# A change to a kernel

A Trainium2 kernel in raw Bass. Each change is traced through the code before it is run; then its result is given, and at the end why.

## The inputs

From the reference program:

~~~python
kernel_name = 'mk_conv_seq_d2_conv_nhwc64_0f0246'
~~~

The reference program's inputs, by name, type and shape:

~~~text
x: float32 [8, 256, 256, 64]
L0_conv_qkv_w: float32 [192, 64]
L0_conv_qkv_b: float32 [192]
L0_conv_proj_w: float32 [64, 64]
L0_conv_proj_b: float32 [64]
L0_conv_logit_scale: float32 [4, 1, 1]
L0_conv_cpb_w1: float32 [512, 2]
L0_conv_cpb_b1: float32 [512]
L0_conv_cpb_w2: float32 [4, 512]
L0_conv_norm1_g: float32 [64]
L0_conv_norm1_b: float32 [64]
L0_conv_norm2_g: float32 [64]
L0_conv_norm2_b: float32 [64]
L0_conv_fc1_w: float32 [256, 64]
L0_conv_fc1_b: float32 [256]
L0_conv_fc2_w: float32 [64, 256]
L0_conv_fc2_b: float32 [64]
L1_conv_w_real: float32 [64, 128, 128]
L1_conv_w_imag: float32 [64, 128, 128]
~~~

## The kernel

This version passes the check below. Parts that the changes do not touch are left out, as marked.

~~~python
from collections import namedtuple
from contextlib import ExitStack
import numpy as np
import concourse.bass as bass
from concourse import mybir
F32 = mybir.dt.float32
ALU = mybir.AluOpType
ACT = mybir.ActivationFunctionType
AX = mybir.AxisListType
P = 128
C = 64
HEADS, HD = 4, 16
WIN = 4
N = WIN * WIN
HID = 256
ROWS = 16
# ... lines 17 to 24 stand in the diff
MODES = 128
T = 256
# ... lines 27 to 29 left out
Group = namedtuple("Group", "base off")
# ... lines 31 to 63 left out
def swin_then_fourier(nc, x, qkv_wt, qkv_b, v_b, proj_wt, proj_b, logit_scale, cpb_w1t, cpb_b1, cpb_w2t,
                      n1g, n1b, n2g, n2b, fc1_wt, fc1_b, fc2_wt, fc2_b, w_real, w_imag,
                      coords, pick, parity, mean, dft, inverse, average, out, y, mix):
    B, H, W, _ = x.shape
    NS = B * H // ROWS
    G = NS * GPS
    BL1, NCH = out.shape[0], C
    HALF = W // 2
    xr = x.rearrange("b h w c -> (b h) w c")
    yr = y.rearrange("b h c w -> (b h) c w")
    with ExitStack() as ctx:
        def sb(name, cols):
            return ctx.enter_context(nc.sbuf_tensor(name, [P, cols], F32))
        def sem(name):
            return ctx.enter_context(nc.semaphore(name))
        ps = ctx.enter_context(nc.psum_tensor("ps", [P, 8, 512], F32))
        arena = sb("arena", 2 * T * C)
        used = [0]
        def carve(cols):
            a = used[0]
            used[0] += cols
            assert used[0] <= 2 * T * C
            return arena[:, a:a + cols]
        ident, ones = carve(P), carve(P)
        wqkv, bqkv = carve(3 * C), carve(3 * C)
        w1 = carve(HID)
        b1 = carve(2)
        w2 = carve(2 * C).rearrange("p (k n) -> p k n", k=2)
        wp = carve(C)
        wpe = carve(2 * C).rearrange("p (e n) -> p e n", e=2)
        wpb = carve(P)
# ... lines 95 to 101 stand in the diff
        relt = [carve(2 * N).rearrange("p (q m) -> p q m", q=2) for _ in range(2)]
        picks = carve(N * P).rearrange("p (m q) -> p m q", m=N)
        cw1, cco = carve(512), carve(RELS)
        cb1 = carve(4)
        cw2 = carve(4 * HEADS).rearrange("p (k h) -> p k h", k=4)
# ... lines 107 to 158 stand in the diff
        xT_sb, squared, logged, rooted, exped, oT_sb = (
            sem(n) for n in ("xT_sb", "squared", "logged", "rooted", "exped", "oT_sb"))
# ... lines 161 to 175 stand in the diff
        m_out = [sem(f"m_out{i}") for i in range(NB)]
        ch_in = [sem(f"ch_in{i}") for i in range(NB)]
        o_ps, o_act, o_dve, rows_out = sem("o_ps"), sem("o_act"), sem("o_dve"), sem("rows_out")
        def there(g):
            return not isinstance(g.base, int) or 0 <= g.base + g.off < G
        def need(eng, s, g, per=1):
            if there(g):
                assert isinstance(g.base, int) or PEEL + g.off >= 0
                eng.wait_ge(s, g.base * per + (g.off + 1) * per)
        def need_norms(eng, s, g, h):
            if there(g) or there(h):
                eng.wait_ge(s, h.base + (h.off + 3))
        def after(eng, *users):
            for s, g in users:
                if there(g):
                    need(eng, s, g)
                    return
        def settled(eng):
            eng.sem_inc(passed, 1)
        def before(g, n=1):
            return Group(g.base, g.off - n)
        def ring(g, n):
            return (g.off + (g.base if isinstance(g.base, int) else 0)) % n
# ... lines 199 to 206 left out
        def ago(s, k):
            return [Group(s, k - d) for d in range(LAG + 2)]
# ... lines 209 to 211 left out
        def _(sp):
# ... lines 213 to 258 left out
                for j in range(2):
                    mix_store(c2 - 1, j)
# ... lines 261 to 297 stand in the diff
                sp.wait_ge(m_out[j], 16 * (NCH // 2))
            def channel_in(b, cq, j, before):
                if before is not None:
# ... lines 301 to 307 stand in the diff
                    channel_in(b, 0, j, b * NCH + j + 1 - NB if b else None)
                with sp.Fori(1, NCH // NB) as cq:
                    for j in range(NB):
                        channel_in(b, cq, j, cq * NB + (b * NCH + j + 1 - NB))
        @block.tensor
        def _(pe):
            mm = pe.matmul
# ... lines 315 to 319 left out
            for k in range(4):
                ins = mm(tr[0:RELS, 0:HEADS], hid[:, k, :], cw2[:, k, :], start=(k == 0), stop=(k == 3))
            ins.then_inc(made, 1)
            pe.wait_ge(set_up, 8)
            for m in range(N):
                ins = mm(acc[:, 0:N * HEADS].rearrange("p (m h) -> p m h", h=HEADS)[:, m, :], picks[0:RELS, m, :],
                         table[0:RELS, :], start=True, stop=True)
            ins.then_inc(made, 1)
            pe.wait_ge(wts, 8)
# ... lines 329 to 334 stand in the diff
                    pe.wait_ge(v_sb, c2 * 2 + (j - 1))
                mm(mmb[j], wri[j][:, 0:P], dftm[:, 0:512], start=True, stop=False)
                mm(mmb[j], wri[j][:, P:2 * P], dftm[:, 512:1024], start=False, stop=True).then_inc(v_ps, 1)
            def mix_step2(c2, j, first):
# ... lines 339 to 341 left out
                for k in range(2):
                    for r in range(2):
                        ins = mm(ps[:, j, k * T:(k + 1) * T], vri[j][:, r * T + k * P:r * T + (k + 1) * P],
# ... lines 345 to 350 left out
            with pe.Fori(1, NCH // 2) as c2:
                for j in range(2):
                    mix_step(c2, j, False)
                for j in range(2):
# ... lines 355 to 441 stand in the diff
                                b = 1 - a
                                ins = mm(V1[b * C:b * C + C, :], ones[a * C:a * C + C, a * C:a * C + C],
                                         sq1x[a * C:a * C + C, :], start=True, stop=True, tile_position=(a * C, b * C))
                        if there(h):
                            for a in range(2):
                                ins = mm(V2[a * C:a * C + C, :], ones[a * C:a * C + C, a * C:a * C + C],
                                         sq2[a * C:a * C + C, :], start=True, stop=True, tile_position=(a * C, a * C))
                        ins.then_inc(var_ps, 1)
                def first_layer(g, kk, M, done):
# ... lines 451 to 461 stand in the diff
                    if there(g):
                        if kk == 0:
                            need(pe, gelu0, g)
                            need(pe, dn2_sb, before(g))
                        else:
                            need(pe, gelu1, g)
                        for a in range(2):
# ... lines 469 to 487 stand in the diff
                    pe.wait_ge(o_dve if j % 2 else o_act, cq * (NB // 2) + (b * (NCH // 2) + j // 2 + 1 - NB // 2))
                for k in range(2):
                    for r in range(2):
                        ins = mm(ps[:, j, k * T:(k + 1) * T], amat[j][:, r * T + k * P:r * T + (k + 1) * P],
# ... lines 492 to 500 left out
        def _(act):
# ... lines 502 to 513 left out
                mix_step(0, j, True)
            with act.Fori(1, NCH // 2) as c2:
# ... lines 516 to 534 stand in the diff
                        f(lss, ssc[ring(g, 2)], ACT.Ln, scale=LNUP).then_inc(logged, 1)
                def root_norm(g):
# ... lines 537 to 542 left out
                def exponent(g):
                    if there(g):
                        need(act, shifted, g)
# ... lines 546 to 555 stand in the diff
                        need(act, sq1x_in, before(g), 32)
                        f(sq1, D1, ACT.Square, bias=be1).then_inc(sq1_sb, 1)
# ... lines 558 to 564 stand in the diff
                        need_norms(act, var_ps, g, h)
                        k = slice(0 if there(g) else 1, 2 if there(h) else 1)
                        f(l12[:, k, :], VV[:, k, :], ACT.Ln, bias=eps).then_inc(l12_sb, 1)
                def root_norms(g, h):
                    if there(g) or there(h):
# ... lines 570 to 573 left out
                        f(r12[:, k, :], l12[:, k, :], ACT.Exp, scale=-0.5).then_inc(r12_sb, 1)
                def gelu(g, kk, M, ready, free, done):
                    if there(g):
# ... lines 577 to 595 stand in the diff
                act.wait_ge(o_ps, cq * NB + (b * NCH + j + 1))
                f(orow[:, :, :, bass.ds(cq * NB + j, 1)].rearrange("p k n c -> p (k n) c"),
                  ps[:, j, :].unsqueeze(2), ACT.Copy).then_inc(o_act, 1)
# ... lines 599 to 615 left out
        def _(dve):
# ... lines 617 to 648 left out
            for e in range(2):
                tt(relb[:, :, :, e], relt[0], relt[1], ALU.add).then_inc(set_up, 1)
            ts(scale, scale, float(np.float32(np.log(100.0))), None, ALU.min).then_inc(set_up, 1)
            dve.wait_ge(made, 7)
# ... lines 653 to 658 stand in the diff
                dve.wait_ge(m_ps, c2 * 2 + j + 1)
                if not first:
# ... lines 661 to 663 left out
                mix_step(0, j, True)
            with dve.Fori(1, NCH // 2) as c2:
# ... lines 666 to 681 stand in the diff
                        dve.tensor_reduce(ss, sq.rearrange("p (n d) -> p n d", d=HD), AX.X, ALU.add).then_inc(summed, 1)
                def clamp(g):
                    if there(g):
                        need(dve, summed, g)
                        need(dve, logged, before(g, 2))
                        ts(ssc[ring(g, 2)], ss, 1e-24, None, ALU.max).then_inc(clamped, 1)
                def turn_k(g):
# ... lines 689 to 695 stand in the diff
                        need(dve, S_ps, before(g))
                        dve.transpose(qT.rearrange("p s q n -> p (s q n)"), qe).then_inc(qT_sb, 1)
# ... lines 698 to 705 stand in the diff
                        need(dve, biased, g)
                        need(dve, shifted, before(g))
                        dve.tensor_reduce(mx.rearrange("p (n e) -> p n e", e=2), prob[ring(g, 2)].rearrange("p (n m e) -> p n e m", m=N, e=2), AX.X, ALU.max)\
                            .then_inc(maxed, 1)
                def sum_prob(g):
                    if there(g):
                        need(dve, exped, g)
                        dve.tensor_reduce(sm.rearrange("p (n e) -> p n e", e=2), prob[ring(g, 2)].rearrange("p (n m e) -> p n e m", m=N, e=2), AX.X, ALU.add)\
                            .then_inc(prob_sum, 1)
                def invert(g):
                    if there(g):
                        need(dve, prob_sum, g)
                        need(dve, probs, before(g))
                        dve.reciprocal(rs, sm).then_inc(prob_rec, 1)
# ... lines 720 to 765 stand in the diff
                                ps[:, j, :].unsqueeze(2)).then_inc(o_dve, 1)
            for i in range(2):
# ... lines 768 to 775 left out
        def _(pool):
            tt = pool.tensor_tensor
            pool.memset(ident, 0.0).then_inc(made_id, 1)
            pool.wait_ge(made_id, 1)
# ... lines 780 to 804 stand in the diff
                        need(pool, rooted, g)
                        r = rn[ring(g, 2)][:, 0]
                        tt(r, r, scale.unsqueeze(1).to_broadcast([P, SLOTS, HEADS]), ALU.mult).then_inc(scaled, 1)
                def norm_k(g):
                    if there(g):
# ... lines 810 to 816 stand in the diff
                    if there(g):
# ... lines 818 to 824 stand in the diff
                    if there(g):
                        need(pool, maxed, g)
                        pr = prob[ring(g, 2)].rearrange("p (n m e) -> p n m e", m=N, e=2)
                        tt(pr, pr, mx.rearrange("p (n e) -> p n e", e=2).unsqueeze(2).to_broadcast([P, N, N, 2]), ALU.subtract).then_inc(shifted, 1)
                def divide(g):
                    if there(g):
# ... lines 831 to 862 stand in the diff
    t = lambda n: np.ascontiguousarray(np.asarray(inputs[L0 + n]).T)
    row = lambda n: np.asarray(inputs[L0 + n]).reshape(1, -1)
# ... lines 865 to 890 left out
~~~

## The check

Each version is built for the chip and then run in the instruction-level simulator with its race detector on. The run must end, and the outputs must be finite and agree with the reference within bounds. A version can fail by a data race, a semaphore race, a deadlock, NaN or inf, wrong values, a read of memory that it has not written, or a refusal by the build. The simulator fills memory that was never written with NaN and refuses most reads of bytes that still belong to an earlier tile.

## Change 1, to the kernel above

~~~diff
--- before.py
+++ after.py
@@ -17,8 +17,7 @@
 QW = 32
 GPS = 4
 SLOTS = 8
-LAG = 7
-SWAP = 4
+LAG = 10
 PEEL = 16
 RELS = (2 * WIN - 1) ** 2
 KERNEL = 25
@@ -95,7 +94,9 @@
         bv, b2 = carve(HEADS), carve(HEADS)
         rsum = carve(8)
         par = carve(4)
-        g1, o1, g2, o2, be1, be2 = (carve(1) for _ in range(6))
+        offs = carve(4)
+        o1, o2, g1, g2 = (offs[:, i:i + 1] for i in range(4))
+        be1, be2, o12 = (carve(1) for _ in range(3))
         scale = carve(HEADS)
         eps, up = carve(1), carve(1)
         relb = carve(2 * 2 * N).rearrange("p (q m e) -> p q m e", q=2, e=2)
@@ -107,52 +108,54 @@
         hid = carve(4 * RELS).rearrange("p (k r) -> p k r", k=4)
         table = carve(HEADS)
         xin = carve(4 * P).rearrange("p (s n) -> p s n", s=4)
-        xT = carve(4 * P).rearrange("p (s n) -> p s n", s=4)
-        xTo = [carve(512) for _ in range(4)]
-        qkv = [carve(3 * 512).rearrange("p (w s n) -> p w s n", w=3, s=SLOTS) for _ in range(4)]
+        xT, xTc = [carve(512) for _ in range(2)], carve(512)
+        xr8 = [carve(512) for _ in range(8)]
+        qk = [carve(1024).rearrange("p (w s n) -> p w s n", w=2, s=SLOTS) for _ in range(2)]
+        vb = [carve(512) for _ in range(4)]
         sq = carve(1024)
         ss, ssc, lss = carve(C), [carve(C) for _ in range(2)], carve(C)
         rn = [carve(C).rearrange("p (w s h) -> p w s h", w=2, s=SLOTS) for _ in range(2)]
         kn = carve(512)
         qe = carve(1024)
-        kT = carve(512).rearrange("p (s q n) -> p s q n", s=SLOTS, q=2)
+        kT = carve(512)
         qT = carve(1024).rearrange("p (s q n) -> p s q n", s=SLOTS, q=2)
         prob = [carve(512) for _ in range(2)]
         mx, sm, rs = (carve(4 * SLOTS) for _ in range(3))
-        pT = carve(512).rearrange("p (s q h i) -> p s q h i", s=SLOTS, q=2, h=2)
+        pT = carve(512)
         vexp = carve(1024).rearrange("p (s h e d) -> p s h e d", s=SLOTS, h=HEADS, e=2)
-        oT = carve(512).rearrange("p (a s i) -> p a s i", a=2, i=N)
-        sq1, sq1x, sq2, x1T, dn2, yg = (carve(512) for _ in range(6))
+        oT = [carve(512) for _ in range(2)]
+        sq1, sq1x, sq2, dn2, yg = (carve(512) for _ in range(5))
+        x1T = [carve(512) for _ in range(4)]
         l12, r12 = (carve(1024).rearrange("p (k n) -> p k n", k=2) for _ in range(2))
-        x1o = [carve(512) for _ in range(4)]
         hT = [carve(1024).rearrange("p (a n) -> p a n", a=2) for _ in range(2)]
-        ystripe = [sb(f"ystripe{i}", ROWS * HALF)[:, :].rearrange("p (r q n) -> p r q n", r=ROWS, q=GPS)
+        ystripe = [sb(f"ystripe{i}", ROWS * HALF)[:, :].rearrange("p (r n) -> p r n", r=ROWS)
                    for i in range(2)]
         NB = 8
         dftm, invm, avgm = sb("dftm", 1024), sb("invm", 512), sb("avgm", 512)
         wri = [sb(f"wri{i}", 2 * P) for i in range(2)]
         vri = [sb(f"vri{i}", 512) for i in range(2)]
         amat = [sb(f"amat{i}", 512) for i in range(NB)]
-        xch = [sb(f"xch{i}", 512) for i in range(NB)]
+        rows = sb("rows", NB * 512)
+        xch = [rows[:, i * 512:(i + 1) * 512] for i in range(NB)]
+        kTx = rows[:, 0:2048].rearrange("p (c s q t) -> p c s q t", c=4, s=SLOTS, q=2)
+        pTx = rows[:, 2048:4096].rearrange("p (c q x h n) -> p c q x h n", c=4, q=2, x=SLOTS, h=2)
+        kTb = rows[:, 0:2048].rearrange("p (c n) -> p c n", c=4)
+        pTb = rows[:, 2048:4096].rearrange("p (c n) -> p c n", c=4)
         orow = arena[:, :].rearrange("p (k n c) -> p k n c", k=2, c=C)
         mmb = [ps[:, 4, :], ps[:, 5, :]]
         acc, tr = ps[:, 6, :], ps[:, 7, :]
         MA, MB = ps[:, 0:2, :], ps[:, 2:4, :]
-        PV = ps[:, 4:6, 0:256]
+        SB, PV = ps[:, 4, :], ps[:, 5, :]
         D1, H2 = ps[:, 6, :], ps[:, 7, :]
         VV = ps[:, 4:6, :]
         V1, V2 = VV[:, 0, :], VV[:, 1, :]
-        XT = MB[:, 0, :]
-        def S(sl):
-            return ps[:, 4 + sl // 4, 256:512]
-        def SC(sl):
-            return sl % 4 * 64
-        SR = ps[:, 4:6, 256:512].rearrange("p b (s n) -> p b s n", n=64)
+        XT = PV
         consts, made, set_up = sem("consts"), sem("made"), sem("set_up")
         made_id, wts = sem("made_id"), sem("wts")
         x_in, y_out = sem("x_in"), [sem("y_out0"), sem("y_out1")]
-        xT_ps, qkvA_ps, qkvB_ps, S_ps, pvA_ps, pvB_ps, proj_ps = (
-            sem(n + "_ps") for n in ("xT", "qkvA", "qkvB", "S", "pvA", "pvB", "proj"))
+        xT_ps, qk_ps, v_ps2, S_ps, pv_ps, proj_ps = (
+            sem(n + "_ps") for n in ("xT", "qk", "vproj", "S", "pv", "proj"))
+        xr_in, kTx_in, pTx_in, xTc_sb = sem("xr_in"), sem("kTx_in"), sem("pTx_in"), sem("xTc_sb")
         var_ps, fc1a_ps, fc1b_ps, fc2a_ps, fc2b_ps = (
             sem(n + "_ps") for n in ("var", "fc1a", "fc1b", "fc2a", "fc2b"))
         sq1x_in = sem("sq1x_in")
@@ -161,15 +164,15 @@
         sq1_sb, sq2_sb, l12_sb, r12_sb = (
             sem(n + "_sb") for n in ("sq1", "sq2", "l12", "r12"))
         gelu0, gelu1 = sem("gelu0"), sem("gelu1")
-        qkvA_sb, qkvB_sb, summed, clamped, kT_sb, qT_sb = (
-            sem(n) for n in ("qkvA_sb", "qkvB_sb", "summed", "clamped", "kT_sb", "qT_sb"))
+        qk_sb, vb_sb, summed, clamped, kT_sb, qT_sb = (
+            sem(n) for n in ("qk_sb", "vb_sb", "summed", "clamped", "kT_sb", "qT_sb"))
         biased, maxed, prob_sum, prob_rec, pT_sb = (
             sem(n) for n in ("biased", "maxed", "prob_sum", "prob_rec", "pT_sb"))
         dn1_sb, x1_sb, dn2_sb = sem("dn1_sb"), sem("x1_sb"), sem("dn2_sb")
-        xo_sb, v0_sb, v1_sb, scaled, kn_sb, qe_sb = (
-            sem(n) for n in ("xo_sb", "v0_sb", "v1_sb", "scaled", "kn_sb", "qe_sb"))
-        shifted, probs, x1o_sb, yg_sb, y_sb = (
-            sem(n) for n in ("shifted", "probs", "x1o_sb", "yg_sb", "y_sb"))
+        v0_sb, v1_sb, scaled, kn_sb, qe_sb = (
+            sem(n) for n in ("v0_sb", "v1_sb", "scaled", "kn_sb", "qe_sb"))
+        shifted, probs, yg_sb, y_sb = (
+            sem(n) for n in ("shifted", "probs", "yg_sb", "y_sb"))
         passed = sem("passed")
         w_in = [sem("w_in0"), sem("w_in1")]
         v_ps, v_sb, m_ps, m_sb = sem("v_ps"), sem("v_sb"), sem("m_ps"), sem("m_sb")
@@ -261,37 +264,56 @@
             for j in range(2):
                 mix_store(NCH // 2 - 1, j)
             def load_x(s, q, g):
-                need(sp, xT_ps, before(g))
-                for a in range(2):
-                    src = xr[bass.ds(s * ROWS, ROWS)][:, a * HALF + q * QW:a * HALF + q * QW + QW, :]
-                    for p in range(4):
-                        sp.dma_start(xin[:, p, a * C:a * C + C], src[:, p * 8:p * 8 + 8, :]).then_inc(x_in, 16)
+                if there(g):
+                    need(sp, xT_ps, before(g))
+                    for a in range(2):
+                        src = xr[bass.ds(s * ROWS + q * WIN, WIN)][:, a * HALF:(a + 1) * HALF, :]
+                        sp.dma_start(xin[:, :, a * C:a * C + C], src.rearrange("r p c -> p r c")).then_inc(x_in, 16)
+            def copy_x(g):
+                if there(g):
+                    need(sp, xT_sb, g)
+                    sp.dma_start(xr8[ring(g, 8)], xT[ring(g, 2)]).then_inc(xr_in, 16)
+            def spread_p(g):
+                if there(g):
+                    need(sp, pT_sb, g)
+                    for c in range(4):
+                        r = slice(32 * c, 32 * c + 32)
+                        sp.dma_start(pTb[r, c, :], pT[r, :]).then_inc(pTx_in, 16)
             def swap_halves(g):
                 if there(g):
                     need(sp, sq1_sb, g)
                     for a in range(2):
                         sp.dma_start(sq1x[a * C:a * C + C, :], sq1[(1 - a) * C:(2 - a) * C, :]).then_inc(sq1x_in, 16)
+            def spread_k(g):
+                if there(g):
+                    need(sp, kT_sb, g)
+                    for c in range(4):
+                        r = slice(32 * c, 32 * c + 32)
+                        sp.dma_start(kTb[r, c, :], kT[r, :]).then_inc(kTx_in, 16)
             def store_y(s, h):
                 need(sp, y_sb, h)
                 for a in range(2):
                     sp.dma_start(
                         yr[bass.ds(s * ROWS, ROWS), :, a * HALF:(a + 1) * HALF].rearrange("r c n -> c r n"),
-                        ystripe[ring(h, 8) // GPS][a * C:(a + 1) * C].rearrange("p r q n -> p r (q n)")).then_inc(y_out[ring(h, 8) // GPS], 16)
+                        ystripe[ring(h, 8) // GPS][a * C:(a + 1) * C]).then_inc(y_out[ring(h, 8) // GPS], 16)
+            def turn(b, k):
+                copy_x(Group(b, k - 1))
+                spread_p(Group(b, k - 5))
+                swap_halves(Group(b, k - 7))
+                spread_k(Group(b, k - 3))
             for i in range(PEEL):
                 load_x(i // GPS, i % GPS, Group(i, 0))
-                swap_halves(Group(i, -SWAP))
-                if i % GPS == 0 and i >= 12:
-                    store_y((i - 12) // GPS, Group(i - 12, GPS - 1))
+                turn(i, 0)
             with sp.Fori(2, NS // 2) as d:
                 for k in range(8):
                     load_x(d * 2 + k // GPS, k % GPS, Group(d * 8, k))
-                    swap_halves(Group(d * 8, k - SWAP))
+                    turn(d * 8, k)
                     if k % GPS == 0:
-                        store_y(d * 2 + (k // GPS - 3), Group(d * 8, k - 12 + GPS - 1))
-            for i in range(G, G + 9):
-                swap_halves(Group(i, -SWAP))
+                        store_y(d * 2 + (k // GPS - 4), Group(d * 8, k - 16 + GPS - 1))
+            for i in range(G, G + 13):
+                turn(i, 0)
                 if i % GPS == 0:
-                    store_y((i - 12) // GPS, Group(i - 12, GPS - 1))
+                    store_y((i - 16) // GPS, Group(i - 16, GPS - 1))
             for i in range(2):
                 sp.wait_ge(y_out[i], 16 * NS)
             for j in range(2):
@@ -301,7 +323,7 @@
                     sp.wait_ge(o_ps, before)
                 c = cq * NB + j
                 sp.dma_start(amat[j][:, :], mix[bass.ds(c, 1)].rearrange("a p n -> (a p) n")).then_inc(ch_in[j], 16)
-                sp.dma_start(xch[j][:, :].rearrange("p (k n) -> p k n", k=2),
+                sp.dma_start(xch[j].rearrange("p (k n) -> p k n", k=2),
                              y[b].rearrange("(k t) c n -> t k c n", k=2)[:, :, bass.ds(c, 1), :].rearrange("t k c n -> t k (c n)")).then_inc(ch_in[j], 16)
             for b in range(BL1):
                 for j in range(NB):
@@ -329,6 +351,10 @@
             mm(tr[:, 0:HEADS], wpb[0:C + 1, :], bv[0:C + 1, :], start=True, stop=True).then_inc(made, 1)
             pe.wait_ge(wts, 9)
             mm(tr[:, 0:HEADS], ones, b2, start=True, stop=True).then_inc(made, 1)
+            pe.wait_ge(wts, 10)
+            for k in range(2):
+                ins = mm(tr[:, k * 4:k * 4 + 4], w1[0:C, k * P:(k + 1) * P], offs[0:C, :], start=True, stop=True)
+            ins.then_inc(made, 1)
             def mix_step(c2, j, first):
                 pe.wait_ge(w_in[j], c2 * 32 + 32)
                 if not first:
@@ -355,87 +381,92 @@
                     mix_step2(c2, j, False)
             pe.wait_ge(m_sb, NCH)
             pe.wait_ge(set_up, 15)
-            pe.wait_ge(wts, 10)
-            pe.wait_ge(made_id, 3)
+            pe.wait_ge(wts, 12)
+            pe.wait_ge(made_id, 4)
             def step(s, k):
-                i0, i1, i2, i3, i4, i5, i6, i7, i8 = ago(s, k)
+                i0, i1, i2, i3, i4, i5, i6, i7, i8, i9, i10, i11 = ago(s, k)
                 def turn_x(g):
                     if there(g):
-                        need(pe, x_in, g, 16 * 8)
-                        after(pe, (gelu1, i6), (qkvB_sb, before(g)))
+                        need(pe, x_in, g, 16 * 2)
+                        after(pe, (oT_sb, i6), (xT_sb, before(g)))
                         for p in range(4):
-                            ins = pe.transpose(XT[:, p * P:(p + 1) * P], xin[:, p, :], ident)
+                            ins = pe.transpose(XT.rearrange("p (x r j e) -> p r x e j", x=N, r=4, e=2)[:, p],
+                                               xin[:, p, :], ident)
                         ins.then_inc(xT_ps, 1)
-                def project_qkv(g, pp, M, done):
-                    if there(g):
-                        if pp == 0:
-                            need(pe, xT_sb, g)
-                            after(pe, (gelu0, i6), (qkvA_sb, before(g)))
-                        for pl in range(2):
+                def project_qk(g):
+                    if there(g):
+                        need(pe, xT_sb, g)
+                        after(pe, (gelu0, i9), (qk_sb, before(g)))
+                        for p in range(4):
                             for a in range(2):
-                                ins = mm(M[:, a, pl * 256:pl * 256 + 3 * C], xT[a * C:a * C + C, 2 * pp + pl, :],
-                                         wqkv[a * C:a * C + C, :], start=True, stop=True, tile_position=(a * C, 0))
-                        ins.then_inc(done, 1)
+                                ins = mm(MA[:, a, p * P:(p + 1) * P], xT[ring(g, 2)][a * C:a * C + C, p * P:(p + 1) * P],
+                                         wqkv[a * C:a * C + C, 0:2 * C], start=True, stop=True, tile_position=(a * C, 0))
+                        ins.then_inc(qk_ps, 1)
+                def project_v(g):
+                    if there(g):
+                        need(pe, xTc_sb, g)
+                        after(pe, (gelu1, i9), (vb_sb, before(g)))
+                        for c in range(4):
+                            for a in range(2):
+                                ins = mm(MB[:, a, c * C:(c + 1) * C],
+                                         xTc[a * C:a * C + C, c * P:(c + 1) * P],
+                                         wqkv[a * C:a * C + C, 2 * C:3 * C], start=True, stop=True, tile_position=(a * C, 0))
+                        ins.then_inc(v_ps2, 1)
                 def scores(g):
                     if there(g):
                         need(pe, qT_sb, g)
-                        need(pe, kT_sb, g)
-                        if there(i5) or there(i7):
-                            need_norms(pe, l12_sb, i5, i7)
+                        need(pe, kTx_in, g, 16 * 4)
+                        if there(i8) or there(i10):
+                            need_norms(pe, l12_sb, i8, i10)
                         else:
-                            after(pe, (oT_sb, i4), (biased, before(g)))
+                            need(pe, biased, before(g))
                         settled(pe)
-                        for sl in range(SLOTS):
+                        sv = SB.rearrange("p (q a c m e) -> p q a c m e", q=2, a=2, c=4, e=2)
+                        for a in range(2):
                             for q in range(2):
                                 for e in range(2):
-                                    c0 = SC(sl) + q * 32
-                                    for cg in range(4):
-                                        r = slice(32 * cg, 32 * cg + 32)
-                                        ins = mm(S(sl)[r, c0 + e:c0 + 32:2], qT[r, sl, q, e:64:2],
-                                                 kT[r, sl, q, e:32:2], start=True, stop=True,
-                                                 tile_position=(32 * cg, 32 * cg))
+                                    for p in range(4):
+                                        ins = mm(sv[32 * p:32 * p + 32, q, a, :, :, e], qT[:, a * 4 + p, q, e:64:2],
+                                                 kTx[:, :, a * 4 + p, q, e:32:2], start=True, stop=True,
+                                                 tile_position=(0, 32 * p))
                         ins.then_inc(S_ps, 1)
-                def weighted(g, d, done):
-                    if there(g):
-                        if d == 0:
-                            need(pe, pT_sb, g)
-                            need(pe, v0_sb, g)
-                            need(pe, v1_sb, g)
-                            if there(i2):
-                                need(pe, biased, i2)
-                            else:
-                                need_norms(pe, l12_sb, i5, i7)
+                def weighted(g):
+                    if there(g):
+                        need(pe, pTx_in, g, 16 * 4)
+                        need(pe, v0_sb, g)
+                        need(pe, v1_sb, g)
+                        if there(i8) or there(i10):
+                            need_norms(pe, l12_sb, i8, i10)
                         else:
-                            need(pe, pvA_ps, g)
+                            need(pe, oT_sb, before(g))
+                            need(pe, xT_sb, i1)
                         settled(pe)
-                        for sl in range(SLOTS):
-                            c0 = (sl // 2 % 2 * 4 + sl // 4 * 2 + sl % 2) * 32 + d * N
-                            for h in range(HEADS):
-                                for b in range(2):
-                                    cg = 2 * b + d
-                                    r = slice(32 * cg, 32 * cg + 32)
-                                    ins = mm(PV[32 * h:32 * h + 32, b, c0:c0 + N], vexp[r, sl, h, :, :],
-                                             pT[r, sl, h // 2, h % 2, :], start=True, stop=True,
-                                             tile_position=(32 * cg, 32 * h))
-                        ins.then_inc(done, 1)
+                        ov = PV.rearrange("p (a s c n) -> p a s c n", a=2, s=4, c=4)
+                        for a in range(2):
+                            for c in range(4):
+                                for h in range(HEADS):
+                                    ins = mm(ov[32 * h:32 * h + 32, a, :, c, :], vexp[:, a * 4 + c, h, :, :],
+                                             pTx[:, :, h // 2, a * 4 + c, h % 2, :], start=True, stop=True,
+                                             tile_position=(0, 32 * h))
+                        ins.then_inc(pv_ps, 1)
                 def project(g):
                     if there(g):
                         need(pe, oT_sb, g)
                         need(pe, x1_sb, before(g))
-                        d1 = D1.rearrange("p (s e n) -> p s e n", s=4, e=2)
+                        d1 = D1.rearrange("p (x e) -> p x e", e=2)
                         for e in range(2):
                             for a in range(2):
-                                ins = mm(d1[a * C:a * C + C, :, e, :], wpe[:, e, :], oT[:, a, :, :],
+                                ins = mm(d1[a * C:a * C + C, :, e], wpe[:, e, :], oT[ring(g, 2)][:, a * 256:(a + 1) * 256],
                                          start=True, stop=True, tile_position=(0, a * C))
                         ins.then_inc(proj_ps, 1)
                 def variances(g, h):
                     if there(g) or there(h):
                         need(pe, sq1x_in, g, 32)
                         need(pe, sq2_sb, h)
-                        if there(i3):
-                            need(pe, oT_sb, i3)
-                        else:
-                            need_norms(pe, l12_sb, i5, i7)
+                        need(pe, biased, i4)
+                        after(pe, (xT_sb, i0), (oT_sb, i6))
+                        if not (there(i4) and there(i6)) and (there(i8) or there(i10)):
+                            need_norms(pe, l12_sb, i8, i10)
                         settled(pe)
                         if there(g):
                             for a in range(2):
@@ -451,11 +482,11 @@
                     if there(g):
                         if kk == 0:
                             need(pe, x1_sb, g)
-                            after(pe, (qkvA_sb, i0), (gelu0, before(g)))
+                            after(pe, (qk_sb, i2), (gelu0, before(g)))
                         else:
-                            after(pe, (qkvB_sb, i0), (gelu1, before(g)))
+                            after(pe, (vb_sb, i2), (gelu1, before(g)))
                         for a in range(2):
-                            ins = mm(M[:, a, :], w1[a * C:a * C + C, kk * P:(kk + 1) * P], x1T[a * C:a * C + C, :],
+                            ins = mm(M[:, a, :], w1[a * C:a * C + C, kk * P:(kk + 1) * P], x1T[ring(g, 4)][a * C:a * C + C, :],
                                      start=True, stop=True, tile_position=(a * C, 0))
                         ins.then_inc(done, 1)
                 def second_layer(g, kk, done):
@@ -469,19 +500,18 @@
                             ins = mm(H2[a * C:a * C + C, :], w2[:, kk, :], hT[kk][:, a, :],
                                      start=(kk == 0), stop=(kk == 1), tile_position=(0, a * C))
                         ins.then_inc(done, 1)
-                scores(i2)
-                project(i4)
-                second_layer(i6, 0, fc2a_ps)
-                second_layer(i6, 1, fc2b_ps)
+                first_layer(i9, 0, MA, fc1a_ps)
+                first_layer(i9, 1, MB, fc1b_ps)
+                weighted(i6)
+                scores(i4)
                 turn_x(i0)
-                weighted(i3, 0, pvA_ps)
-                weighted(i3, 1, pvB_ps)
-                project_qkv(i0, 0, MA, qkvA_ps)
-                project_qkv(i0, 1, MB, qkvB_ps)
-                variances(i4, i6)
-                first_layer(i5, 0, MA, fc1a_ps)
-                first_layer(i5, 1, MB, fc1b_ps)
-            over_groups(pe, step, 1)
+                project(i7)
+                second_layer(i9, 0, fc2a_ps)
+                second_layer(i9, 1, fc2b_ps)
+                project_qk(i1)
+                project_v(i1)
+                variances(i7, i9)
+            over_groups(pe, step, 4)
             def channel(b, cq, j, first):
                 pe.wait_ge(ch_in[j], cq * 32 + (b * (NCH // NB) + 1) * 32)
                 if not first:
@@ -516,19 +546,14 @@
                 for j in range(2):
                     mix_step(c2, j, False)
             def step(s, k):
-                i0, i1, i2, i3, i4, i5, i6, i7, i8 = ago(s, k)
+                i0, i1, i2, i3, i4, i5, i6, i7, i8, i9, i10, i11 = ago(s, k)
                 def keep_x(g):
                     if there(g):
                         need(act, xT_ps, g)
-                        need(act, qkvB_ps, before(g))
-                        need(act, xo_sb, before(g))
-                        f(xT.rearrange("p s (n j e) -> p (s n) j e", j=WIN, e=2),
-                          XT.rearrange("p (n e j) -> p n j e", e=2, j=WIN), ACT.Copy).then_inc(xT_sb, 1)
-                def square(g):
-                    if there(g):
-                        need(act, qkvB_sb, g)
-                        need(act, summed, before(g))
-                        f(sq, qkv[ring(g, 4)][:, 0:2].rearrange("p w s n -> p (w s n)"), ACT.Square).then_inc(squared, 1)
+                        need(act, qk_ps, before(g, 2))
+                        need(act, xr_in, before(g), 16)
+                        need(act, xTc_sb, before(g, 2))
+                        f(xT[ring(g, 2)], XT, ACT.Copy).then_inc(xT_sb, 1)
                 def log_norm(g):
                     if there(g):
                         need(act, clamped, g)
@@ -546,10 +571,9 @@
                         f(prob[ring(g, 2)], prob[ring(g, 2)], ACT.Exp).then_inc(exped, 1)
                 def keep_o(g):
                     if there(g):
-                        need(act, pvB_ps, g)
-                        need(act, proj_ps, before(g))
-                        f(oT.rearrange("p a (s b j) i -> p b (a s) (j i)", b=2, j=2),
-                          PV.rearrange("p b (s n) -> p b s n", n=32), ACT.Copy).then_inc(oT_sb, 1)
+                        need(act, pv_ps, g)
+                        need(act, proj_ps, before(g, 2))
+                        f(oT[ring(g, 2)], PV, ACT.Copy).then_inc(oT_sb, 1)
                 def square1(g):
                     if there(g):
                         need(act, proj_ps, g)
@@ -558,7 +582,7 @@
                 def square2(g):
                     if there(g):
                         need(act, fc2b_ps, g)
-                        need_norms(act, var_ps, i5, i7)
+                        need_norms(act, var_ps, i8, i10)
                         f(sq2, H2, ACT.Square, bias=be2).then_inc(sq2_sb, 1)
                 def log_norms(g, h):
                     if there(g) or there(h):
@@ -577,19 +601,18 @@
                         need(act, ready, g)
                         need(act, free, before(g))
                         f(hT[kk], M, ACT.Gelu, bias=b1[:, kk:kk + 1]).then_inc(done, 1)
-                gelu(i6, 0, MA, fc1a_ps, fc2a_ps, gelu0)
-                gelu(i6, 1, MB, fc1b_ps, fc2b_ps, gelu1)
-                square(i1)
-                square1(i4)
+                keep_o(i6)
+                gelu(i9, 0, MA, fc1a_ps, fc2a_ps, gelu0)
+                gelu(i9, 1, MB, fc1b_ps, fc2b_ps, gelu1)
+                square1(i7)
+                keep_x(i0)
                 act.preload_act_table_set(EXP_SET)
-                log_norm(i1)
-                root_norm(i1)
-                keep_x(i0)
-                square2(i6)
-                keep_o(i3)
-                exponent(i2)
-                log_norms(i4, i6)
-                root_norms(i4, i6)
+                square2(i9)
+                log_norm(i2)
+                root_norm(i2)
+                exponent(i4)
+                log_norms(i7, i9)
+                root_norms(i7, i9)
                 act.preload_act_table_set(GELU_SET)
             over_groups(act, step, 4)
             def put(b, cq, j):
@@ -653,6 +676,9 @@
             dve.tensor_copy(be1, tr[:, 0:1]).then_inc(wts, 1)
             dve.wait_ge(made, 8)
             ts(be2, b2[:, 0:1], tr[:, 0:1], None, ALU.subtract).then_inc(wts, 1)
+            dve.wait_ge(made, 9)
+            tt(b1, b1, tr[:, 0:8:4], ALU.add).then_inc(wts, 1)
+            tt(o12, o1, o2, ALU.add).then_inc(wts, 1)
             dve.wait_ge(set_up, 14)
             dve.tensor_copy(rsum[:, 0:1], eps).then_inc(set_up, 1)
             def mix_step(c2, j, first):
@@ -666,16 +692,26 @@
                 for j in range(2):
                     mix_step(c2, j, False)
             def step(s, k):
-                i0, i1, i2, i3, i4, i5, i6, i7, i8 = ago(s, k)
-                def qkv_out(g, pp, M, ready, done):
-                    if there(g):
-                        need(dve, ready, g)
-                        if pp == 0:
-                            need(dve, v1_sb, before(g, 4))
-                        tt(qkv[ring(g, 4)][:, :, 4 * pp:4 * pp + 4, :].rearrange("p w s n -> p s w n"),
-                           M.rearrange("p a (s n) -> p (a s) n", s=2)[:, :, 0:3 * C].rearrange("p s (w n) -> p s w n", w=3),
-                           bqkv.rearrange("p (w n) -> p w n", w=3).unsqueeze(1).to_broadcast([P, 4, 3, C]),
-                           ALU.add).then_inc(done, 1)
+                i0, i1, i2, i3, i4, i5, i6, i7, i8, i9, i10, i11 = ago(s, k)
+                def qk_out(g):
+                    if there(g):
+                        need(dve, qk_ps, g)
+                        need(dve, qe_sb, before(g, 2))
+                        tt(qk[ring(g, 2)].rearrange("p w s n -> p s w n"),
+                           MA.rearrange("p a (s w n) -> p (a s) w n", s=4, w=2),
+                           bqkv[:, 0:2 * C].rearrange("p (w n) -> p w n", w=2).unsqueeze(1).to_broadcast([P, SLOTS, 2, C]),
+                           ALU.add).then_inc(qk_sb, 1)
+                def v_out(g):
+                    if there(g):
+                        need(dve, v_ps2, g)
+                        need(dve, v1_sb, before(g, 4))
+                        dve.tensor_copy(vb[ring(g, 4)].rearrange("p (a n) -> p a n", a=2), MB[:, :, 0:256]).then_inc(vb_sb, 1)
+                def regroup_x(g):
+                    if there(g):
+                        need(dve, xT_sb, g)
+                        need(dve, v_ps2, before(g))
+                        dve.tensor_copy(xTc.rearrange("p (c s t) -> p c s t", c=4, s=4),
+                                        xT[ring(g, 2)].rearrange("p (s c t) -> p c s t", s=4, c=4)).then_inc(xTc_sb, 1)
                 def sum_squares(g):
                     if there(g):
                         need(dve, squared, g)
@@ -689,7 +725,7 @@
                     if there(g):
                         need(dve, kn_sb, g)
                         need(dve, S_ps, before(g))
-                        dve.transpose(kT.rearrange("p s q n -> p (s q n)"), kn).then_inc(kT_sb, 1)
+                        dve.transpose(kT, kn).then_inc(kT_sb, 1)
                 def turn_q(g):
                     if there(g):
                         need(dve, qe_sb, g)
@@ -698,8 +734,9 @@
                 def bias(g):
                     if there(g):
                         need(dve, S_ps, g)
-                        tt(prob[ring(g, 2)].rearrange("p (b s n) -> p b s n", b=2, n=64), SR,
-                           relb.rearrange("p q m e -> p (q m e)").unsqueeze(1).unsqueeze(2).to_broadcast([P, 2, 4, 64]),
+                        tt(prob[ring(g, 2)].rearrange("p (q x t) -> p q x t", q=2, x=SLOTS),
+                           SB.rearrange("p (q x t) -> p q x t", q=2, x=SLOTS),
+                           relb.rearrange("p q m e -> p q (m e)").unsqueeze(2).to_broadcast([P, 2, SLOTS, 2 * N]),
                            ALU.add).then_inc(biased, 1)
                 def maximum(g):
                     if there(g):
@@ -720,46 +757,46 @@
                 def turn_prob(g):
                     if there(g):
                         need(dve, probs, g)
-                        need(dve, pvB_ps, before(g))
-                        dve.transpose(pT.rearrange("p s q h i -> p (s q h i)"), prob[ring(g, 2)]).then_inc(pT_sb, 1)
+                        need(dve, pv_ps, before(g))
+                        dve.transpose(pT, prob[ring(g, 2)]).then_inc(pT_sb, 1)
                 def normed1(g):
                     if there(g):
-                        need_norms(dve, r12_sb, i5, i7)
+                        need_norms(dve, r12_sb, i8, i10)
                         need(dve, x1_sb, before(g))
                         stt(D1, D1, be1, r12[:, 0, :], ALU.add, ALU.mult).then_inc(dn1_sb, 1)
                 def add1(g):
                     if there(g):
                         need(dve, dn1_sb, g)
-                        need(dve, xo_sb, g)
-                        need(dve, fc1b_ps, before(g))
-                        need(dve, x1o_sb, before(g))
-                        stt(x1T, D1, g1, xTo[ring(g, 4)], ALU.mult, ALU.add).then_inc(x1_sb, 1)
+                        need(dve, xr_in, g, 16)
+                        need(dve, y_sb, before(g, 4))
+                        stt(x1T[ring(g, 4)], D1, g1, xr8[ring(g, 8)], ALU.mult, ALU.add).then_inc(x1_sb, 1)
                 def normed2(g):
                     if there(g):
-                        need_norms(dve, r12_sb, i5, i7)
+                        need_norms(dve, r12_sb, i8, i10)
                         need(dve, yg_sb, before(g))
                         stt(dn2, H2, be2, r12[:, 1, :], ALU.add, ALU.mult).then_inc(dn2_sb, 1)
                 def gain2(g):
                     if there(g):
                         need(dve, dn2_sb, g)
                         need(dve, y_sb, before(g))
-                        ts(yg, dn2, g2, None, ALU.mult).then_inc(yg_sb, 1)
-                normed1(i5)
-                add1(i5)
-                normed2(i7)
-                bias(i2)
-                turn_prob(i3)
-                maximum(i2)
-                gain2(i7)
-                sum_squares(i1)
-                clamp(i1)
-                turn_k(i1)
-                qkv_out(i0, 0, MA, qkvA_ps, qkvA_sb)
-                qkv_out(i0, 1, MB, qkvB_ps, qkvB_sb)
-                turn_q(i1)
-                sum_prob(i2)
-                invert(i2)
-            over_groups(dve, step, 4)
+                        ts(yg, dn2, g2, o12, ALU.mult, ALU.add).then_inc(yg_sb, 1)
+                regroup_x(i1)
+                normed1(i8)
+                add1(i8)
+                turn_prob(i5)
+                normed2(i10)
+                gain2(i10)
+                sum_squares(i2)
+                clamp(i2)
+                bias(i4)
+                maximum(i4)
+                turn_k(i3)
+                turn_q(i3)
+                qk_out(i1)
+                v_out(i1)
+                sum_prob(i4)
+                invert(i4)
+            over_groups(dve, step, 8)
             def put(b, cq, j):
                 dve.wait_ge(o_ps, cq * NB + (b * NCH + j + 1))
                 dve.tensor_copy(orow[:, :, :, bass.ds(cq * NB + j, 1)].rearrange("p k n c -> p (k n) c"),
@@ -780,25 +817,25 @@
             pool.affine_select(out=ident, in_=ident, compare_op=ALU.not_equal, fill=1.0, base=0,
                                pattern=[[-1, P]], channel_multiplier=1).then_inc(made_id, 1)
             pool.memset(qe, 0.0).then_inc(made_id, 1)
-            pool.wait_ge(made_id, 3)
+            pool.memset(rows[:, :], 0.0).then_inc(made_id, 1)
+            pool.wait_ge(made_id, 4)
             pool.wait_ge(consts, consts_in)
             pool.wait_ge(set_up, 15)
             def step(s, k):
-                i0, i1, i2, i3, i4, i5, i6, i7, i8 = ago(s, k)
-                def add_o1(g):
-                    if there(g):
-                        need(pool, xT_sb, g)
-                        need(pool, x1_sb, before(g, 4))
-                        tt(xTo[ring(g, 4)].rearrange("p (s e n) -> p s e n", s=4, e=2),
-                           xT.rearrange("p s (n e) -> p s e n", e=2),
-                           o1.unsqueeze(2).unsqueeze(3).to_broadcast([P, 4, 2, C]), ALU.add).then_inc(xo_sb, 1)
+                i0, i1, i2, i3, i4, i5, i6, i7, i8, i9, i10, i11 = ago(s, k)
+                def square(g):
+                    if there(g):
+                        need(pool, qk_sb, g)
+                        need(pool, summed, before(g))
+                        q = qk[ring(g, 2)].rearrange("p w s n -> p (w s n)")
+                        tt(sq, q, q, ALU.mult).then_inc(squared, 1)
                 def expand_v(g):
                     if there(g):
-                        need(pool, qkvB_sb, g)
-                        need(pool, pvB_ps, before(g))
+                        need(pool, vb_sb, g)
+                        need(pool, pv_ps, before(g))
                         for e, done in ((0, v0_sb), (1, v1_sb)):
                             tt(vexp.rearrange("p s h e d -> p (s h) e d")[:, :, e, :],
-                               qkv[ring(g, 4)][:, 2].rearrange("p s (h d) -> p (s h) d", h=HEADS),
+                               vb[ring(g, 4)].rearrange("p (n d) -> p n d", d=HD),
                                par[:, e:e + 1].unsqueeze(2).to_broadcast([P, 32, HD]), ALU.mult).then_inc(done, 1)
                 def scale_norm(g):
                     if there(g):
@@ -810,7 +847,7 @@
                         need(pool, rooted, g)
                         need(pool, kT_sb, before(g))
                         tt(kn.rearrange("p (n d) -> p n d", d=HD),
-                           qkv[ring(g, 4)][:, 1].rearrange("p s (h d) -> p (s h) d", d=HD),
+                           qk[ring(g, 2)][:, 1].rearrange("p s (h d) -> p (s h) d", d=HD),
                            rn[ring(g, 2)][:, 1].rearrange("p s h -> p (s h)").unsqueeze(2).to_broadcast([P, 32, HD]),
                            ALU.mult).then_inc(kn_sb, 1)
                 def norm_q(g):
@@ -818,7 +855,7 @@
                         need(pool, scaled, g)
                         need(pool, qT_sb, before(g))
                         tt(bass.AP(tensor=qe.tensor, offset=qe.offset, ap=[qe.ap[0], [64, 16], [48, 2], [1, HD]]),
-                           qkv[ring(g, 4)][:, 0].rearrange("p s (q h d) -> p (s q) h d", q=2, h=2),
+                           qk[ring(g, 2)][:, 0].rearrange("p s (q h d) -> p (s q) h d", q=2, h=2),
                            rn[ring(g, 2)][:, 0].rearrange("p s (q h) -> p (s q) h", q=2).unsqueeze(3).to_broadcast([P, 16, 2, HD]),
                            ALU.mult).then_inc(qe_sb, 1)
                 def shift(g):
@@ -831,32 +868,25 @@
                         need(pool, prob_rec, g)
                         pr = prob[ring(g, 2)].rearrange("p (n m e) -> p n m e", m=N, e=2)
                         tt(pr, pr, rs.rearrange("p (n e) -> p n e", e=2).unsqueeze(2).to_broadcast([P, N, N, 2]), ALU.mult).then_inc(probs, 1)
-                def add_o2(g):
-                    if there(g):
-                        need(pool, x1_sb, g)
-                        need(pool, y_sb, before(g, 4))
-                        tt(x1o[ring(g, 4)], x1T, o2.to_broadcast([P, 512]), ALU.add).then_inc(x1o_sb, 1)
                 def add2(g):
                     if there(g):
                         need(pool, yg_sb, g)
-                        need(pool, x1o_sb, g)
                         r = ring(g, 8)
                         if r % GPS == 0:
                             if there(before(g, 8)):
                                 pool.wait_ge(y_out[r // GPS], g.base * 4 + (g.off - r) * 4)
-                        v = "p (n r j) -> p n r j"
-                        tt(ystripe[r // GPS][:, :, r % GPS, :].rearrange("p r (n j) -> p n r j", j=WIN),
-                           yg.rearrange(v, r=ROWS, j=WIN), x1o[ring(g, 4)].rearrange(v, r=ROWS, j=WIN),
+                        v = "p (x r j e) -> p x r e j"
+                        tt(ystripe[r // GPS][:, r % GPS * WIN:(r % GPS + 1) * WIN, :].rearrange("p r (x e j) -> p x r e j", x=N, j=WIN),
+                           yg.rearrange(v, r=WIN, j=WIN, e=2), x1T[ring(g, 4)].rearrange(v, r=WIN, j=WIN, e=2),
                            ALU.add).then_inc(y_sb, 1)
-                divide(i3)
-                add_o2(i5)
-                add_o1(i1)
-                shift(i2)
-                add2(i7)
-                scale_norm(i1)
-                norm_k(i1)
-                norm_q(i1)
-                expand_v(i2)
+                divide(i5)
+                square(i2)
+                expand_v(i5)
+                add2(i10)
+                shift(i4)
+                scale_norm(i2)
+                norm_k(i2)
+                norm_q(i2)
             over_groups(pool, step, 8)
 def arrays_of(inputs):
     L0, L1 = "L0_conv_", "L1_conv_"
~~~

### Trace

1. The diff, hunk by hunk.
- `LAG` 7 to 10, `SWAP` removed.
- `offs` holds `o1, o2, g1, g2`; new `o12`.
- Buffers: `xT[2]`, `xTc`, `xr8[8]`, `qk[2]`, `vb[4]`, `oT[2]`, `x1T[4]`; `rows` holds `xch` and aliases `kTx/kTb`, `pTx/pTb`. PSUM: `SB` bank 4, `PV` and `XT` bank 5, `V1`, `V2` still banks 4, 5.
- Semaphores renamed; new `xr_in`, `kTx_in`, `pTx_in`, `xTc_sb`.
- SP: `load_x` with 2 DMAs, new `copy_x`, `spread_p`, `spread_k`, stores delayed to 16 groups.
- PE set-up: `w1` times `offs` into `tr`.
- PE step: strided transposes, `project_qk`, `project_v`, K=128 `scores` and `weighted`, new order, unroll 4.
- ACT: `keep_x`, `keep_o` rewritten, `square` removed.
- DVE set-up `b1`, `o12`; `qk_out`, `v_out`, `regroup_x`, unroll 8.
- Pool: `memset(rows)`, `square` added, `add_o1`, `add_o2` removed.

2. Arena space, limit `2*T*C` = 32768 columns. Constants: 256+384+256+2+128+64+128+128 = 1346; 8+8+4+4+3+4+2 = 33; `relb` 128, `relt` 64, `picks` 2048, `cw1/cco` 561, 4+16, `hid` 196, `table` 4; sum 4400. Working: `xin` 512, `xT` 1024, `xTc` 512, `xr8` 4096, `qk` 2048, `vb` 2048, `sq` 1024, 256, 128, `kn` 512, `qe` 1024, `kT` 512, `qT` 1024, `prob` 1024, 96, `pT` 512, `vexp` 1024, `oT` 1024, 2560, `x1T` 2048, 2048, `hT` 2048; sum 27104. Total 31504 columns, 126016 bytes against 131072. It fits with 5056 bytes spare. `rows` equals the old eight `xch`. `ystripe` needs `HALF` = 128, as 4×32 had before.

3. Set-up. The added DVE line is `tt(b1, b1, tr[:, 0:8:4], ALU.add)` after `dve.wait_ge(made, 9)`; the matmul into `tr` waits `wts` 10, which follows the `be2` read of `tr`. `wts` ends at 12, matching `pe.wait_ge(wts, 12)`. The loads of `o1..g2` and `b1` are left out. All four `offs` columns keep their names, so their writers carry over. `made_id` counts ident, select, `qe`, `rows` = 4, matching both waits.

4. Is the memset of `rows` ordered before SP's spreads? `spread_k` waits `kT_sb(g)`, from `kn_sb(g)`, issued by Pool after `pool.wait_ge(made_id, 4)`. That chain closes it. In phase two `xch` loads follow the `y_out` waits.

5. DMA semaphores. The Trainium skill, "DMA: Bandwidth & Descriptors", warns that two DMAs in flight on one semaphore let a count pass early. For `xr_in`, one DMA per group: `copy_x(g)` waits `xT_sb(g)`, and `keep_x(g)` waited `xr_in, before(g), 16`, so group g−1 has landed first. `kTx_in`: `spread_k(g)` ← `kT_sb(g)` ← `S_ps(g-1)` ← `kTx_in` 64g; the wait is for all four. This chain also protects `kT` and `kTb` against overwriting. `pTx_in` has the same chain through `pv_ps(g-1)`. `x_in`: 2 DMAs, `per` = 32, gated by `xT_ps(g-1)`. Every wait value is a full batch total.

6. `xr8` ring. `copy_x(g)` overwrites the slot read by `add1(g-8)`. `xT_sb(g)` ← `keep_x(g)` waits `xTc_sb(g-2)`, which DVE issues in step g−1; `add1(g-8)` runs in DVE step g, later. So that line does not close it. Through PE: `xT_sb(g)` ← `xT_ps(g)`, `turn_x(i0)` in PE step g. Before it PE waited `x1_sb(i9)` = g−9 in `first_layer`; `project(i7)`, which waits `x1_sb(g-8)`, comes after `turn_x` in that step. So `xT_ps(g)` carries only `x1_sb(g-9)`.

7. Other paths into `copy_x(g)`, issued in SP `turn` g+1. Before it SP ran `load_x(g+1)` (`xT_ps(g)` only) and turn g: `swap_halves(g-7)` waits `sq1_sb(g-7)` ← `square1` waits `proj_ps(g-7)` ← `project(g-7)` waits `x1_sb, before(g)` = `x1_sb(g-8)`. For g = 8: `swap_halves(1)`, `proj_ps` ≥ 2, `x1_sb` ≥ 1, so `add1(0)` is complete. ACT's `square1(i7)` before `keep_x(i0)` gives the same edge. The suspicion of step 6 closes.

8. Bank 5 in step t: `weighted(t-6)`, `keep_o`, `turn_x(t)`, `keep_x`, `V2`, `log_norms`. `turn_x` waits `oT_sb(i6)`; `variances` waits `xT_sb(i0)`, else `oT_sb(i6)`; `weighted` waits `l12_sb` of (i8,i10). Early: t=6 waits `xT_sb(5)`; t=7 `variances(0,-2)` writes bank 4 after `biased(3)`; t=8 `weighted(2)` waits `l12_sb` ≥ −2+3 = 1, which ACT issues after `keep_x(7)`. For t<6, `turn_x` waits `xT_sb(t-1)`. Bank 4: `scores` waits `l12_sb`, else `biased(g-1)`. Tail t=G+9: i4 absent, so the `l12_sb` wait applies. Both banks are covered.

9. MA, MB. `project_qk(i1)` waits `gelu0(i9)`, `first_layer(i9)` waits `qk_sb(i2)`, the previous step's group; MB likewise with `gelu1`, `vb_sb`. `qk[2]`: `qe_sb(g-2)` is Pool's last instruction on that group; `square` is covered by `rooted`. `norm_k(g-2)` precedes on the same queue, a read, and DVE's earlier `turn_k(i3)` waits `kn_sb(g-2)` exactly. Closed.

10. `prob` ring: `bias(g)` rewrites the slot `turn_prob(g-2)` read a step earlier on DVE; `S_ps(g)` follows PE's `weighted(g-2)` wait on `pTx_in`, hence `pT_sb(g-2)`. `x1T[4]`: `add1(g)` waits `y_sb(g-4)`; the fc1 read of g−4 lies upstream of that.

11. Deadlock? Step t: PE `first_layer(t-9)` needs DVE step t−1. `weighted(t-6)` needs SP turn t−1 and Pool step t−1. `scores(t-4)` needs `spread_k` of turn t−1. `project(t-7)` needs `x1_sb(t-8)`, DVE step t, which needs `xT_sb(t-1)` and `r12_sb` of step t−1. DVE `turn_prob(t-5)` needs `pv_ps(t-6)`, early in PE step t. `keep_x(t)` needs `xr_in(t-1)`, the first act of turn t, after `load_x(t)`. `turn_k(t-3)` needs `S_ps(t-4)`, before SP's `spread_k`. No cycle appears. Stores: first at d=2, k=0, stripe 0 with `Group(16,-13)` = 3; last at i=G+12, stripe G/4−1. `add2(8)` in step 18 finds stripe 0 issued at turn 16. `PEEL + off` = 16−13 ≥ 0.

12. Values. `XT` columns are (x, r, j, e) with w = 8x+4e+j. Slot p takes partitions c (x within four), r, j, e. `kTx[:, c, slot, q, e::2]` is block-diagonal, so row block c of K selects window group c; output (q, a, c, m, e) on quadrant p. `bias` broadcasts `relb` per q over 8 slots, rows being (head, token). After transposing, `pT` has partitions (p, m, e), columns (q, a, c, h2, n), matching `pTb` to `pTx`. `xTc` tokens per c are (s, t), matching `vexp[:, a*4+c]`. `ov` gives (a, s, c, n) = (a, x, n), and `d1[..., e]` is (x, n, e), matching `xr8`. `o1` moves into `b1` and `o12`. V now has no `bqkv` add: the printed old add ran over its columns too, while `bv` passes through `wpb` into `be1`; the filling of `bqkv[:, 2C:]` is left out.

13. Legality. The strided transpose output is fp32, so the paired-slot rule in the Trainium skill, "PSUM — Partial Sum Buffer", for narrow elements does not reach it. Row tiles a=0,1 write separate banks of MA, MB; `scores` and `weighted` use column tiles only. Pool touches no PSUM. The `pe.transpose` output has three free dims and `add2` four; the Trainium skill gives a 4-D operand layout.

14. Weighing. No printed line yields a certain fault. The riskiest new access is `copy_x` into `xr8`, closed by `need(pe, x1_sb, before(g))` in `project` through `proj_ps` and `square1`. Remaining risks, in order: an unordered edge in tail or set-up lines left out, a builder refusal of a strided operand, the V bias. A pass is the likeliest result.

Verdict before the run: it passes the check (chance of passing: 62 in 100).

### Result

The version passed the check. It also gave the right result on a Trainium2 chip.

## Why change 1 passed

A near version failed with a data race:

~~~text
PsumBankConflict: PSUM bank conflict (core 0): Activation READ(ps) and the earlier DVE READ(ps) both use PSUM bank 2, partitions 0-31, and nothing orders them: the earlier instruction is DVE instruction #98 and engine Activation is only synchronized with DVE instructions through #96.
Prior Instruction I-7036 : DVE TensorCopy wait:S[vproj_ps]>=1 out=[dt.float32@arena_set+12016:[[32768, 128], [1, 512]]] in=[dt.float32@ps_set+1024:[[4096, 128], [512, 2], [1, 256]]]  update:S[vb_sb]++1
[cut]
~~~

From that version to this one (the hunks that bear on the fault; 10 others are left out):

~~~diff
--- before.py
+++ after.py
@@ -150,5 +150,5 @@
         VV = ps[:, 4:6, :]
         V1, V2 = VV[:, 0, :], VV[:, 1, :]
-        XT = MB[:, :, 256:512]
+        XT = PV
         consts, made, set_up = sem("consts"), sem("made"), sem("set_up")
         made_id, wts = sem("made_id"), sem("wts")
@@ -389,7 +389,7 @@
                     if there(g):
                         need(pe, x_in, g, 16 * 2)
-                        after(pe, (gelu1, i9), (xT_sb, before(g)))
+                        after(pe, (oT_sb, i6), (xT_sb, before(g)))
                         for p in range(4):
-                            ins = pe.transpose(XT[:, p // 2, :].rearrange("p (x r j e) -> p r x e j", x=N, r=2, e=2)[:, p % 2],
+                            ins = pe.transpose(XT.rearrange("p (x r j e) -> p r x e j", x=N, r=4, e=2)[:, p],
                                                xin[:, p, :], ident)
                         ins.then_inc(xT_ps, 1)
@@ -440,4 +440,5 @@
                         else:
                             need(pe, oT_sb, before(g))
+                            need(pe, xT_sb, i1)
                         settled(pe)
                         ov = PV.rearrange("p (a s c n) -> p a s c n", a=2, s=4, c=4)
@@ -464,5 +465,5 @@
                         need(pe, sq2_sb, h)
                         need(pe, biased, i4)
-                        need(pe, oT_sb, i6)
+                        after(pe, (xT_sb, i0), (oT_sb, i6))
                         if not (there(i4) and there(i6)) and (there(i8) or there(i10)):
                             need_norms(pe, l12_sb, i8, i10)
@@ -551,8 +551,8 @@
                     if there(g):
                         need(act, xT_ps, g)
-                        need(act, v_ps2, before(g))
+                        need(act, qk_ps, before(g, 2))
                         need(act, xr_in, before(g), 16)
-                        need(act, xTc_sb, before(g))
-                        f(xT.rearrange("p (x b n) -> p b x n", x=N, b=2), XT.rearrange("p b (x n) -> p b x n", x=N), ACT.Copy).then_inc(xT_sb, 1)
+                        need(act, xTc_sb, before(g, 2))
+                        f(xT[ring(g, 2)], XT, ACT.Copy).then_inc(xT_sb, 1)
                 def log_norm(g):
                     if there(g):
~~~

The weak place is the bank that receives the transposed input. In the near version `XT = MB[:, :, 256:512]` shared banks 2 and 3 with the V projection. The message names DVE's copy out of `ps_set+1024` (1024/512 = bank 2) with `update:S[vb_sb]++1`, which is `v_out`. The ScalarE reader is not named, but in the group loop only `keep_x` fits: the wait `S[vproj_ps]>=1` is that of group 0, and `gelu`, the other ScalarE reader of `MB`, comes after DVE's later `add1`, through `first_layer`. That step waited `need(act, v_ps2, before(g))`, the same semaphore that releases `v_out`, so both reads could start together. The columns were disjoint, 0:256 against 256:512. The Trainium skill, "PSUM — Partial Sum Buffer", states the deciding rule: two engines in one bank and quadrant collide, read against read and at disjoint columns included. The message agrees with it.

`XT = PV` moves the transpose to bank 5, whose only printed readers in the group loop are on ScalarE: `keep_o`, `keep_x`, `log_norms`. TensorE's writes there are guarded by `after(pe, (oT_sb, i6), (xT_sb, before(g)))` in `turn_x`, by `after(pe, (xT_sb, i0), (oT_sb, i6))` in `variances`, and by `need(pe, xT_sb, i1)` or the `l12_sb` wait in `weighted`. The remaining readers of `MB`, `v_out` and `gelu`, are ordered through TensorE by `(vb_sb, i2)` and `(gelu1, i9)`. The version also gave the right result on a chip.

The trace in hindsight. Step 8 decided it: it walked bank 5 through early, steady and tail steps and named the waits that guard `XT = PV`; step 9 closed `MB`. Two details of the trace are false, neither with effect on its verdict. Step 2 counts `relb` as 128 columns where `carve(2 * 2 * N)` gives 64, so the total is 31440 columns, 125760 bytes, with 5312 bytes spare. Step 8 places its tail case at t=G+9, where `i9` is G and `variances` no longer runs; with `i4` absent the `l12_sb` wait in `variances` applies from t=G+4 to t=G+8. Step 14 named `copy_x` into `xr8` as the riskiest access, while the near version broke on bank sharing of `XT`; removing the wait chain for `xr8` was not run. Step 3 rested on left-out loads of `o1..g2` and `b1`, and step 12 on the left-out filling of `bqkv`. The result settles those doubts: the V bias is accounted for without the old `bqkv` add, the strided transpose output and the four-dimensional `add2` operand build, and the detector found no unordered edge in set-up or tail.

To carry over. When a change places a PSUM intermediate in a bank that already holds another result, list every engine that reads or writes that bank, disjoint columns and read-only pairs included, and find the semaphore that orders each cross-engine pair. Two readers released by the same producer semaphore are not ordered with each other.
